# Rescheduling of the token-shift pre-scaling work: finer steps, driven from the projection generator, with the mix/projection call sequence rebalanced around routing

A Trainium2 kernel in Tile, reviewed for correctness before it was run.

## The reference

~~~python
import numpy as np
import jax
import jax.numpy as jnp
def _softmax(x, axis=-1):
    return jax.nn.softmax(x, axis=axis)
def _gelu(x):
    return jax.nn.gelu(x, approximate=True)
def _silu(x):
    return jax.nn.silu(x)
def _sigmoid(x):
    return jax.nn.sigmoid(x)
def _layernorm(x, axis=-1, eps=1e-05):
    m = jnp.mean(x, axis=axis, keepdims=True)
    v = jnp.var(x, axis=axis, keepdims=True)
    return (x - m) / jnp.sqrt(v + eps)
def _scatter_add(tgt, idx, src, axis=0):
    return tgt.at[idx].add(src)
def _segment_sum(src, seg, n):
    return jax.ops.segment_sum(src, seg, n)
kernel_name = 'mk_prb_d1_jaxref_r4_db5d02'
def setup_inputs(seed: int=0):
    np.random.seed(seed)
    _w = jnp.asarray
    def _L0_attn_setup():
        import jax, jax.numpy as jnp
        from jax import lax
        import numpy as np
        B, T, C = (8, 512, 256)
        ATT_SCALE = 1.0
        LN_EPS = 1e-05
        def _layernorm(x, g, b):
            mu = jnp.mean(x, axis=-1, keepdims=True)
            var = jnp.mean(jnp.square(x - mu), axis=-1, keepdims=True)
            return (x - mu) * lax.rsqrt(var + LN_EPS) * g + b
        def _wkv_scan(k, v, td):
            kT = jnp.swapaxes(k, 0, 1)
            vT = jnp.swapaxes(v, 0, 1)
            def step(carry, kv):
                num, den = carry
                kt, vt = kv
                den = den * td + kt
                num = num * td + kt * vt
                return ((num, den), num / (den + 1e-08))
            z = jnp.zeros((k.shape[0], k.shape[2]), dtype=k.dtype)
            _, wkvT = lax.scan(step, (z, z), (kT, vT))
            return jnp.swapaxes(wkvT, 0, 1)
        def _reference_tuple_inner(x, time_decay, time_mix_k, time_mix_v, time_mix_r, Wk, Wv, Wr, Wo, ln_g, ln_b):
            x = _layernorm(x, ln_g, ln_b)
            last_x = jnp.pad(x[:, :-1], ((0, 0), (1, 0), (0, 0)))
            k = (x * time_mix_k + last_x * (1.0 - time_mix_k)) @ Wk.T
            v = (x * time_mix_v + last_x * (1.0 - time_mix_v)) @ Wv.T
            r = (x * time_mix_r + last_x * (1.0 - time_mix_r)) @ Wr.T
            k = k * ATT_SCALE
            td = jnp.exp(time_decay)
            wkv = _wkv_scan(jnp.exp(k), v, td)
            out = jax.nn.sigmoid(r) * wkv @ Wo.T
            new_state = x[:, -1:]
            return (out, new_state)
        key = jax.random.key(seed)
        ks = jax.random.split(key, 10)
        scale = 1.0 / np.sqrt(C)
        x = jax.random.normal(ks[0], (B, T, C), dtype=jnp.float32)
        Wk = jax.random.normal(ks[1], (C, C), dtype=jnp.float32) * scale
        Wv = jax.random.normal(ks[2], (C, C), dtype=jnp.float32) * scale
        Wr = jax.random.normal(ks[3], (C, C), dtype=jnp.float32) * scale
        Wo = jax.random.normal(ks[4], (C, C), dtype=jnp.float32) * scale
        decay_init = jnp.linspace(0.1, 0.45, C, dtype=jnp.float32)
        time_decay = jnp.log(decay_init / (1.0 - decay_init))
        time_mix_k = jax.random.uniform(ks[5], (1, 1, C), dtype=jnp.float32) * 0.375
        time_mix_v = jax.random.uniform(ks[6], (1, 1, C), dtype=jnp.float32) * 0.5
        time_mix_r = jax.random.uniform(ks[7], (1, 1, C), dtype=jnp.float32) * 0.375
        ln_g = jnp.ones((C,), dtype=jnp.float32)
        ln_b = jnp.zeros((C,), dtype=jnp.float32)
        return {'x': x, 'time_decay': time_decay, 'time_mix_k': time_mix_k, 'time_mix_v': time_mix_v, 'time_mix_r': time_mix_r, 'Wk': Wk, 'Wv': Wv, 'Wr': Wr, 'Wo': Wo, 'ln_g': ln_g, 'ln_b': ln_b}
    _L0_attn_in = _L0_attn_setup()
    def _L0_ffn_setup():
        import jax, jax.numpy as jnp
        import numpy as np
        EMBED_DIM = 256
        NUM_EXPERTS = 8
        ACTIVE_EXPERTS = 2
        B, S = (2, 512)
        key = jax.random.key(seed)
        ks = jax.random.split(key, 8)
        D, E, H = (EMBED_DIM, NUM_EXPERTS, 4 * EMBED_DIM)
        sd = 1.0 / np.sqrt(D)
        sh = 1.0 / np.sqrt(H)
        x = jax.random.normal(ks[0], (B, S, D), dtype=jnp.float32)
        W1 = jax.random.uniform(ks[1], (E, D, H), jnp.float32, -sd, sd)
        b1 = jax.random.uniform(ks[2], (E, H), jnp.float32, -sd, sd)
        W2 = jax.random.uniform(ks[3], (E, H, D), jnp.float32, -sh, sh)
        b2 = jax.random.uniform(ks[4], (E, D), jnp.float32, -sh, sh)
        Wr = jax.random.uniform(ks[5], (D, E), jnp.float32, -sd, sd)
        br = jax.random.uniform(ks[6], (E,), jnp.float32, -sd, sd)
        return {'x': x, 'W1': W1, 'b1': b1, 'W2': W2, 'b2': b2, 'Wr': Wr, 'br': br}
    _L0_ffn_in = _L0_ffn_setup()
    _d = {'L0_attn_x': _L0_attn_in['x'], 'L0_attn_time_decay': _L0_attn_in['time_decay'], 'L0_attn_time_mix_k': _L0_attn_in['time_mix_k'], 'L0_attn_time_mix_v': _L0_attn_in['time_mix_v'], 'L0_attn_time_mix_r': _L0_attn_in['time_mix_r'], 'L0_attn_Wk': _L0_attn_in['Wk'], 'L0_attn_Wv': _L0_attn_in['Wv'], 'L0_attn_Wr': _L0_attn_in['Wr'], 'L0_attn_Wo': _L0_attn_in['Wo'], 'L0_attn_ln_g': _L0_attn_in['ln_g'], 'L0_attn_ln_b': _L0_attn_in['ln_b'], 'L0_ffn_W1': _L0_ffn_in['W1'], 'L0_ffn_b1': _L0_ffn_in['b1'], 'L0_ffn_W2': _L0_ffn_in['W2'], 'L0_ffn_b2': _L0_ffn_in['b2'], 'L0_ffn_Wr': _L0_ffn_in['Wr'], 'L0_ffn_br': _L0_ffn_in['br']}
    _x0 = _d['L0_attn_x']
    _d['L0_attn_x'] = jax.random.normal(jax.random.fold_in(jax.random.key(seed), 1), (2, 2048, 256), dtype=_x0.dtype)
    del _x0
    return _d
def reference(L0_attn_x, L0_attn_time_decay, L0_attn_time_mix_k, L0_attn_time_mix_v, L0_attn_time_mix_r, L0_attn_Wk, L0_attn_Wv, L0_attn_Wr, L0_attn_Wo, L0_attn_ln_g, L0_attn_ln_b, L0_ffn_W1, L0_ffn_b1, L0_ffn_W2, L0_ffn_b2, L0_ffn_Wr, L0_ffn_br):
    def _L0_attn_ref(x, time_decay, time_mix_k, time_mix_v, time_mix_r, Wk, Wv, Wr, Wo, ln_g, ln_b):
        import jax, jax.numpy as jnp
        from jax import lax
        import numpy as np
        B, T, C = (8, 512, 256)
        ATT_SCALE = 1.0
        LN_EPS = 1e-05
        def _layernorm(x, g, b):
            mu = jnp.mean(x, axis=-1, keepdims=True)
            var = jnp.mean(jnp.square(x - mu), axis=-1, keepdims=True)
            return (x - mu) * lax.rsqrt(var + LN_EPS) * g + b
        def _wkv_scan(k, v, td):
            kT = jnp.swapaxes(k, 0, 1)
            vT = jnp.swapaxes(v, 0, 1)
            def step(carry, kv):
                num, den = carry
                kt, vt = kv
                den = den * td + kt
                num = num * td + kt * vt
                return ((num, den), num / (den + 1e-08))
            z = jnp.zeros((k.shape[0], k.shape[2]), dtype=k.dtype)
            _, wkvT = lax.scan(step, (z, z), (kT, vT))
            return jnp.swapaxes(wkvT, 0, 1)
        def _reference_tuple_inner(x, time_decay, time_mix_k, time_mix_v, time_mix_r, Wk, Wv, Wr, Wo, ln_g, ln_b):
            x = _layernorm(x, ln_g, ln_b)
            last_x = jnp.pad(x[:, :-1], ((0, 0), (1, 0), (0, 0)))
            k = (x * time_mix_k + last_x * (1.0 - time_mix_k)) @ Wk.T
            v = (x * time_mix_v + last_x * (1.0 - time_mix_v)) @ Wv.T
            r = (x * time_mix_r + last_x * (1.0 - time_mix_r)) @ Wr.T
            k = k * ATT_SCALE
            td = jnp.exp(time_decay)
            wkv = _wkv_scan(jnp.exp(k), v, td)
            out = jax.nn.sigmoid(r) * wkv @ Wo.T
            new_state = x[:, -1:]
            return (out, new_state)
        return _reference_tuple_inner(x, time_decay, time_mix_k, time_mix_v, time_mix_r, Wk, Wv, Wr, Wo, ln_g, ln_b)[0]
    def _L0_ffn_ref(x, W1, b1, W2, b2, Wr, br):
        import jax, jax.numpy as jnp
        import numpy as np
        EMBED_DIM = 256
        NUM_EXPERTS = 8
        ACTIVE_EXPERTS = 2
        B, S = (2, 512)
        E, K = (NUM_EXPERTS, ACTIVE_EXPERTS)
        scores = jax.nn.relu(jnp.einsum('bsd,de->bse', x, Wr) + br)
        _, topk_idx = jax.lax.top_k(scores, K)
        mask = jnp.sum(jax.nn.one_hot(topk_idx, E, dtype=scores.dtype), axis=-2)
        masked = jnp.where(mask > 0, scores, -jnp.inf)
        router_weight = jax.nn.softmax(masked, axis=-1) * mask
        h = jax.nn.relu(jnp.einsum('bsd,edh->ebsh', x, W1) + b1[:, None, None, :])
        y = jnp.einsum('ebsh,ehd->ebsd', h, W2) + b2[:, None, None, :]
        out = jnp.einsum('bse,ebsd->bsd', router_weight, y)
        return out
    x = L0_attn_x
    xn = _layernorm(x, axis=-1)
    x = x + _L0_attn_ref(xn, L0_attn_time_decay, L0_attn_time_mix_k, L0_attn_time_mix_v, L0_attn_time_mix_r, L0_attn_Wk, L0_attn_Wv, L0_attn_Wr, L0_attn_Wo, L0_attn_ln_g, L0_attn_ln_b) + _L0_ffn_ref(xn, L0_ffn_W1, L0_ffn_b1, L0_ffn_W2, L0_ffn_b2, L0_ffn_Wr, L0_ffn_br)
    return x
_drawn_inputs = setup_inputs
def setup_inputs(seed=0):
    import zlib
    import numpy as np
    out = dict(_drawn_inputs(seed))
    spreads = {'L0_attn_ln_g': (1.0, 0.2), 'L0_attn_ln_b': (0.0, 0.1)}
    factors = {'L0_attn_time_mix_r': 2.734, 'L0_ffn_b1': 5.723, 'L0_ffn_b2': 4.651}
    for name, (base, spread) in spreads.items():
        noise = np.random.default_rng([zlib.crc32(name.encode()), seed]).standard_normal(out[name].shape)
        drawn = base * np.exp(spread * noise) if base else spread * noise
        out[name] = jnp.asarray(drawn.astype(out[name].dtype))
    for name, factor in factors.items():
        out[name] = (out[name] * factor).astype(out[name].dtype)
    return out
~~~

## The kernel before

This version passed the check below.

~~~python
from contextlib import ExitStack
import concourse.bass as bass
import concourse.tile as tile
from concourse import mybir
from concourse.bass import ts
from concourse.masks import make_identity
from concourse._compat import with_exitstack
F32 = mybir.dt.float32
BF16 = mybir.dt.bfloat16
F16 = mybir.dt.float16
I32 = mybir.dt.int32
AF = mybir.ActivationFunctionType
ALU = mybir.AluOpType
AX = mybir.AxisListType
PSUM = bass.MemoryType.PSUM
DRAM = bass.MemoryType.DRAM
SP = mybir.EngineType.SP
LN_EPS = 1e-5
DEN_EPS = 1e-8
FLT_MAX = 3.4028234663852886e38
@with_exitstack
def rwkv_moe_block(
    ctx: ExitStack,
    tc: tile.TileContext,
    x: bass.AP,
    time_decay: bass.AP,
    time_mix_k: bass.AP,
    time_mix_v: bass.AP,
    time_mix_r: bass.AP,
    wkT: bass.AP,
    wvT: bass.AP,
    wrT: bass.AP,
    woT: bass.AP,
    ln_g: bass.AP,
    ln_b: bass.AP,
    w1: bass.AP,
    b1: bass.AP,
    w2: bass.AP,
    b2: bass.AP,
    w_router: bass.AP,
    b_router: bass.AP,
    out: bass.AP,
):
    nc = tc.nc
    P = 128
    B, T, C = x.shape
    E, _, H = w1.shape
    K = 2
    NC = C // P
    NH = H // P
    TB = 512
    NS = TB // P
    NTOK = B * T
    NB = NTOK // TB
    BPS = T // TB
    NT = NTOK // P
    NU = K * NT + E - 1
    NPAIR = K * NT // 2
    NSING = NU - 2 * NPAIR
    NRARE = 2
    NW = NPAIR + NSING
    KMAX = (NU + 1) // 2
    NFULL = -((E * (2 * P - 1) - K * NTOK) // (2 * P))
    ROW = C + 2 * E
    HT = NT // 2
    EW = 32
    x_rows = x.rearrange("b t d -> (b t) d")
    x_t = x.rearrange("b (n p) d -> p (b n) d", p=P)
    out_rows = out.rearrange("b t d -> (b t) d")
    out_t = out.rearrange("b (n p) d -> p (b n) d", p=P)
    const = ctx.enter_context(tc.tile_pool(name="const", bufs=1))
    dram = ctx.enter_context(tc.tile_pool(name="dram", bufs=1, space=DRAM))
    small = ctx.enter_context(tc.tile_pool(name="small", bufs=2))
    kvr_pool = ctx.enter_context(tc.tile_pool(name="kvr", bufs=NB // 2))
    ps_h = ctx.enter_context(tc.tile_pool(name="ps_h", bufs=2, space=PSUM))
    ps_y = ctx.enter_context(tc.tile_pool(name="ps_y", bufs=2, space=PSUM))
    ps_a = ctx.enter_context(tc.tile_pool(name="ps_a", bufs=2, space=PSUM))
    ps_t = ctx.enter_context(tc.tile_pool(name="ps_t", bufs=2, space=PSUM))
    table = dram.tile([NTOK, ROW], F32, name="table")
    acc = dram.tile([NTOK + 2 * P, C], F32, name="acc")
    rare = dram.tile([NTOK + 2 * P, C], F32, name="rare")
    table_t = table.rearrange("(n p) r -> p n r", p=P)
    rare_t = rare[0:NTOK, :].rearrange("(n p) d -> p n d", p=P)
    acc_t = acc[0:NTOK, :].rearrange("(n p) d -> p n d", p=P)
    projecting = ctx.enter_context(ExitStack())
    mixes = projecting.enter_context(tc.tile_pool(name="mixes", bufs=6))
    routing = ctx.enter_context(ExitStack())
    xa_pool = routing.enter_context(tc.tile_pool(name="xa", bufs=1))
    rout = routing.enter_context(tc.tile_pool(name="rout", bufs=1))
    fronts = routing.enter_context(ExitStack())
    rpool = fronts.enter_context(tc.tile_pool(name="rpool", bufs=2, side="right"))
    xts = []
    def load_x(b):
        t = rpool.tile([P, NS, C], F32, tag="x", bufs=NB - 1, name=f"x_{b}")
        if b:
            nc.sync.dma_start(t, x_t[:, ts(b, NS), :])
        else:
            for i in (slice(0, 1), slice(1, 2), slice(2, NS)):
                nc.sync.dma_start(t[:, i, :], x_t[:, i, :])
        xts.append(t)
    load_x(0)
    NV = 6
    n_rows = E * NH + NV * NC
    rows = rpool.tile([n_rows, P], F32, bufs=1, name="rows")
    vectors = (
        time_decay,
        time_mix_k.rearrange("a b c -> (a b c)"),
        time_mix_v.rearrange("a b c -> (a b c)"),
        time_mix_r.rearrange("a b c -> (a b c)"),
        ln_g,
        ln_b,
    )
    nc.scalar.dma_start(rows[0 : E * NH, :], b1.rearrange("e (c p) -> (e c) p", p=P))
    for i, v in enumerate(vectors):
        r0 = E * NH + i * NC
        nc.scalar.dma_start(rows[r0 : r0 + NC, :], v.rearrange("(c p) -> c p", p=P))
    wr_sb = const.tile([P, NC, EW], F32, name="wr_sb")
    nc.gpsimd.memset(wr_sb, 0.0)
    nc.scalar.dma_start(wr_sb[:, :, 0:E], w_router.rearrange("(c p) e -> p c e", p=P))
    br_bc = const.tile([P, E], F32, name="br_bc")
    nc.scalar.dma_start(br_bc, b_router.rearrange("(a e) -> a e", a=1).to_broadcast([P, E]))
    attn_w = []
    for b, (nm, src) in zip((4, 5, 6, NB), (("wk", wkT), ("wv", wvT), ("wr", wrT), ("wo", woT))):
        while len(xts) < b:
            load_x(len(xts))
        t = const.tile([P, NC, C], F32, name=nm)
        nc.sync.dma_start(t, src.rearrange("(c p) o -> p c o", p=P))
        attn_w.append(t)
    wk_sb, wv_sb, wrr_sb, wo_sb = attn_w
    ident = const.tile([P, P], F32, name="ident")
    make_identity(nc, ident)
    power = rout.tile([P, HT], F32, name="power")
    nc.vector.memset(power, -0.5)
    prio = rout.tile([P, NT, E], F32, name="prio")
    for e in range(E):
        nc.vector.memset(prio[:, :, e : e + 1], float(E - e))
    den_eps = const.tile([P, 1], F32, name="den_eps")
    nc.vector.memset(den_eps, DEN_EPS)
    ones = const.tile([P, P], BF16, name="ones")
    nc.vector.memset(ones, 1.0)
    restart = rout.tile([P, E, NT], F32, name="restart")
    nc.vector.memset(restart, 1.0)
    nc.vector.memset(restart[:, :, 0:1], 0.0)
    restart3 = rout.tile([P, 3, E], F32, name="restart3")
    nc.vector.memset(restart3, 1.0)
    nc.vector.memset(restart3[:, :, 0:1], 0.0)
    rr_all = rout.tile([P, NT], F32, name="rr_all")
    ve_all = rout.tile([P, NT], F32, name="ve_all")
    sd2 = const.tile([P, NT], F32, name="sd2")
    sps = [ps_y.tile([P, HT, EW], F32, tag="py", name=f"sp{h}") for h in range(2)]
    rrs, mrrs, xaTs = [None] * NB, [None] * NB, [None] * NB
    mvs = [None] * NB
    def mk(nm, shape):
        return rpool.tile(shape, F32, bufs=1, name=nm)
    def stats(b, i0=0, i1=NS):
        if i0 == 0:
            mvs[b] = (mk(f"st_{b}", [P, NS, 6]), mk(f"mv_{b}", [P, NS, 2]))
        st, mv = mvs[b]
        for i in range(i0, i1):
            nc.vector.bn_stats(st[:, i, :], xts[b][:, i, :])
            nc.vector.bn_aggr(mv[:, i, :], st[:, i, :])
        if i1 < NS:
            return
        mean, var = mv[:, :, 0], mv[:, :, 1]
        at = ts(b, NS)
        w = mk(f"w_{b}", [P, NS])
        nc.gpsimd.tensor_scalar(w, var, 1.0 + LN_EPS, LN_EPS * LN_EPS, ALU.mult, ALU.add)
        rrs[b] = rr_all[:, at]
        nc.gpsimd.tensor_tensor(rrs[b], w, power[:, 0:NS], ALU.pow)
        nc.gpsimd.tensor_scalar(ve_all[:, at], var, LN_EPS, 0.0, ALU.add, ALU.add)
        mrrs[b] = (mean, mk(f"mrr_{b}", [P, NS]))
    def divisors(half):
        at = slice(half * HT, (half + 1) * HT)
        nc.gpsimd.tensor_tensor(rs[:, at], ve_all[:, at], power, ALU.pow)
    def undivided():
        inv_rr = rt("inv_rr", (P, NT))
        nc.vector.reciprocal(inv_rr, rr_all)
        nc.vector.tensor_tensor(sd2, rs, inv_rr, ALU.mult)
    x2s = [None] * NB
    def normed(b):
        xt = xts[b]
        mean, mrr = mrrs[b]
        nc.vector.scalar_tensor_tensor(mrr, mean, -1.0, rrs[b], ALU.mult, ALU.mult)
        x2 = x2s[b] = rpool.tile([P, NS, C], F32, tag="x2", bufs=3, name=f"x2_{b}")
        for t in range(NS):
            r, m = rrs[b][:, t : t + 1], mrr[:, t : t + 1]
            if t:
                nc.vector.tensor_scalar(x2[:, t, :], xt[:, t, :], r, m, ALU.mult, ALU.add)
            else:
                nc.scalar.activation(x2[:, t, :], xt[:, t, :], AF.Identity, bias=m, scale=r)
        nc.sync.dma_start(table_t[:, ts(b, NS), 0:C], x2)
    x2Ts = [None] * NB
    def turned(b):
        x2 = x2s[b]
        x2T = x2Ts[b] = rpool.tile([P, NC, TB], F32, tag="x2T", name=f"x2T_{b}")
        xaT = xaTs[b] = xa_pool.tile([P, NC, TB + 1], F32, name=f"xaT_{b}")
        if b % BPS == 0:
            nc.gpsimd.memset(xaT[:, :, 0:1], 0.0)
        else:
            nc.gpsimd.tensor_copy(xaT[:, :, 0:1], xaTs[b - 1][:, :, TB : TB + 1])
        tps = []
        for c in range(NC):
            tp = ps_t.tile([P, TB], F32, tag="pt", name=f"tp_{b}_{c}")
            for t in range(NS):
                nc.tensor.transpose(tp[:, ts(t, P)], x2[:, t, ts(c, P)], ident)
            tps.append(tp)
            if b:
                nc.scalar.copy(x2T[:, c, :], tp)
            nc.scalar.activation(
                xaT[:, c, 1 : TB + 1], tp, AF.Identity, bias=vec(5, c), scale=vec(4, c)
            )
        if b == 0:
            for c in range(NC):
                nc.scalar.copy(x2T[:, c, :], tps[c])
    s8s = [None] * NB
    def scored(b):
        p8 = ps_a.tile([P, P], F32, tag="pa", name=f"p8_{b}")
        for c in range(NC):
            for t in range(NS):
                nc.tensor.matmul(
                    p8[t * EW : (t + 1) * EW, :], wr_sb[:, c, :], x2Ts[b][:, c, ts(t, P)],
                    start=(c == 0), stop=(c == NC - 1), skip_group_check=True,
                    tile_position=(0, t * EW),
                )
        s8s[b] = rpool.tile([P, P], F32, tag="s8", name=f"s8_{b}")
        nc.scalar.copy(s8s[b], p8)
    def routed(b):
        i = b * NS % HT
        sp = sps[b * NS // HT][:, i : i + NS, :]
        nc.tensor.transpose(sp.rearrange("p t e -> p (t e)"), s8s[b], ident)
    blends = [[] for _ in range(NB)]
    NDX = 3
    ahead = []
    def preparer():
        for b in range(NDX, NB):
            for i in range(3):
                m = mixes.tile([P, NC, TB], F32, tag="mix", name=f"mix{i}_{b}")
                for c in range(NC):
                    nc.scalar.activation(
                        m[:, c, :], xaTs[b][:, c, 0:TB], AF.Copy, scale=unmixed[:, i, c : c + 1]
                    )
                ahead.append(m)
                yield
    preparing = preparer()
    def prepare(n):
        for _ in range(n):
            next(preparing)
    def blender():
        for b in range(NB):
            now, last = xaTs[b][:, :, 1 : TB + 1], xaTs[b][:, :, 0:TB]
            if b < NDX:
                dx = mixes.tile([P, NC, TB], F32, tag="dx", bufs=1, name=f"dx_{b}")
                for c in (slice(0, 1), slice(1, NC)) if b == 0 else (slice(0, NC),):
                    nc.vector.tensor_tensor(dx[:, c, :], now[:, c, :], last[:, c, :], ALU.subtract)
            for i in range(3):
                if b < NDX:
                    m = mixes.tile([P, NC, TB], F32, tag="mix", name=f"mix{i}_{b}")
                    by, other = dx, last
                else:
                    m = ahead.pop(0)
                    by, other = now, m
                for c in range(NC):
                    nc.vector.scalar_tensor_tensor(
                        m[:, c, :], by[:, c, :], vec(1 + i, c), other[:, c, :],
                        ALU.mult, ALU.add,
                    )
                blends[b].append(m)
                yield
    blending = blender()
    def mix(n):
        for _ in range(n):
            next(blending)
    kvr = [None] * NB
    def pieces():
        for b in range(NB):
            pool = kvr_pool if b < NB // 2 else kvr_late
            kvr[b] = pool.tile([P, 3, NC, TB], F32, tag="kvr", name=f"kvr_{b}")
            for i, (w, f, sign) in enumerate(
                ((wk_sb, AF.Exp, 1.0), (wv_sb, AF.Copy, 1.0), (wrr_sb, AF.Exp, -1.0))
            ):
                for o in range(NC):
                    m = blends[b][i]
                    p = ps_a.tile([P, TB], F32, tag="pa", name=f"p{i}_{b}_{o}")
                    for c in range(NC):
                        nc.tensor.matmul(
                            p, w[:, c, ts(o, P)], m[:, c, :], start=(c == 0), stop=(c == NC - 1)
                        )
                    nc.scalar.activation(kvr[b][:, i, o, :], p, f, scale=sign)
                    yield
    projected = pieces()
    def some(n):
        for _ in range(n):
            next(projected)
    def rt(nm, shape=(P, NT, E), dtype=F32, tag=None):
        return rout.tile(list(shape), dtype, tag=tag or nm, name=nm)
    rs = rt("rs", (P, NT))
    score, rest, cand = rt("score"), rt("rest"), rt("cand")
    hot1, hot2 = rt("hot1"), rt("hot2")
    m1, m2, top = rt("m1", (P, NT)), rt("m2", (P, NT)), rt("top", (P, NT))
    hot = rt("hot", (P, E, NT), BF16)
    def bt(ap, n=NT):
        return ap.unsqueeze(2).to_broadcast([P, n, E])
    def be(ap):
        return ap.unsqueeze(2).to_broadcast([P, E, NT])
    def first_best(s, m, h):
        nc.vector.tensor_reduce(m, s, AX.X, ALU.max)
        nc.vector.tensor_tensor(cand, s, bt(m), ALU.is_equal)
        nc.vector.tensor_tensor(cand, cand, prio, ALU.mult)
        nc.vector.tensor_reduce(top, cand, AX.X, ALU.max)
        nc.vector.tensor_tensor(h, cand, bt(top), ALU.is_equal)
    def best_two():
        for half in range(2):
            t = slice(half * HT, (half + 1) * HT)
            nc.vector.tensor_tensor(
                score[:, t, :], sps[half][:, :, 0:E], bt(sd2[:, t], HT), ALU.mult
            )
        nc.vector.tensor_tensor(
            score, score, br_bc.unsqueeze(1).to_broadcast([P, NT, E]), ALU.add
        )
        nc.vector.tensor_scalar_max(score, score, 0.0)
        first_best(score, m1, hot1)
        flat = "p t e -> p (t e)"
        nc.vector.scalar_tensor_tensor(
            rest.rearrange(flat), hot1.rearrange(flat), -FLT_MAX, score.rearrange(flat),
            ALU.mult, ALU.add,
        )
        first_best(rest, m2, hot2)
        nc.vector.tensor_tensor(hot.rearrange("p e t -> p t e"), hot1, hot2, ALU.add)
    order = ctx.enter_context(tc.manual_schedule())
    idle = rpool.tile([P, TB], BF16, bufs=1, name="idle")
    nc.vector.memset(idle, 0.0)
    warm = ps_h.tile([P, TB], F32, tag="ph", name="warm")
    def keep_warm(n):
        for _ in range(n):
            nc.tensor.matmul(warm, idle[:, 0:P], idle, start=True, stop=True)
    keep_warm(13)
    stats(0)
    stats(1, 0, 2)
    normed(0)
    colp = ps_t.tile([P, n_rows], F32, tag="pt", name="colp")
    nc.tensor.transpose(colp, rows, ident[:n_rows, :n_rows])
    cols = const.tile([P, n_rows], F32, name="cols")
    nc.scalar.copy(cols, colp)
    b1cols = dram.tile([E, P, NH], F32, name="b1cols")
    def vec(i, c):
        j = E * NH + i * NC + c
        return cols[:, j : j + 1]
    td = const.tile([P, NC], F32, name="td")
    unmixed = const.tile([P, 3, NC], F32, name="unmixed")
    stats(1, 2, NS)
    keep_warm(4)
    turned(0)
    mix(1)
    upper = const.tile([P, P], BF16, name="upper")
    nc.gpsimd.memset(upper, 1.0)
    nc.gpsimd.affine_select(
        out=upper, in_=upper, compare_op=ALU.is_gt, fill=0.0, base=0,
        pattern=[[1, P]], channel_multiplier=-1,
    )
    def count(nm, n, dtype=F32, base=0, step=1, chan=0, pool=rout):
        t = pool.tile([P, n], dtype, name=nm)
        nc.gpsimd.iota(
            t, [[step, n]], base=base, channel_multiplier=chan,
            allow_small_or_imprecise_dtypes=True,
        )
        return t
    CH = 8
    def ramp(nm, n):
        t = rout.tile([P, n, 2], F16, name=nm)
        nc.gpsimd.iota(
            t, [[1, n], [0, 2]], base=0, channel_multiplier=0,
            allow_small_or_imprecise_dtypes=True,
        )
        return t
    lo_iota, hi_iota = ramp("lo_iota", P), ramp("hi_iota", NU)
    e_iota = count("e_iota", E)
    k_iota = count("k_iota", KMAX)
    u_iota = count("u_iota", NSING, base=2 * NPAIR)
    token = rout.tile([P, NT], F16, name="token")
    for i in range(2):
        nc.gpsimd.iota(
            token[:, i * HT : (i + 1) * HT], [[P, HT]], base=(-NTOK // 2, 1)[i],
            channel_multiplier=1, allow_small_or_imprecise_dtypes=True,
        )
    rest_row = rout.tile([P, NU], F32, name="rest_row")
    nc.gpsimd.iota(
        rest_row[:, 0 : NU - 1].rearrange("p (a b) -> p a b", b=2), [[0, NU // 2], [P, 2]],
        base=NTOK, channel_multiplier=1, allow_small_or_imprecise_dtypes=True,
    )
    nc.gpsimd.iota(
        rest_row[:, NU - 1 : NU], [[0, 1]], base=NTOK, channel_multiplier=1,
        allow_small_or_imprecise_dtypes=True,
    )
    less = rout.tile([P, NU], F32, name="less")
    nc.gpsimd.tensor_scalar(less, rest_row, float(-NTOK // 2), 0.0, ALU.add, ALU.add)
    zero = rpool.tile([P, C], F32, bufs=1, name="zero")
    nc.gpsimd.memset(zero, 0.0)
    normed(1)
    keep_warm(8)
    some(2)
    turned(1)
    nc.scalar.activation(td, cols[:, E * NH : E * NH + NC], AF.Exp)
    mix(2)
    some(2)
    scored(0)
    stats(2)
    stats(3)
    normed(2)
    some(1)
    routed(0)
    scored(1)
    turned(2)
    mix(1)
    some(1)
    routed(1)
    normed(3)
    mix(1)
    some(1)
    turned(3)
    scored(2)
    some(1)
    stats(4)
    mix(1)
    normed(4)
    some(1)
    routed(2)
    turned(4)
    scored(3)
    stats(5)
    stats(6)
    divisors(0)
    normed(5)
    some(1)
    routed(3)
    turned(5)
    some(1)
    scored(4)
    stats(7)
    normed(6)
    some(1)
    routed(4)
    turned(6)
    scored(5)
    normed(7)
    divisors(1)
    mix(1)
    some(1)
    routed(5)
    turned(7)
    scored(6)
    mix(2)
    nc.vector.tensor_scalar(
        unmixed.rearrange("p a c -> p (a c)"),
        cols[:, E * NH + NC : E * NH + 4 * NC], -1.0, 1.0, ALU.mult, ALU.add,
    )
    prepare(2)
    some(1)
    scored(7)
    routed(6)
    mix(1)
    some(1)
    routed(7)
    undivided()
    best_two()
    nc.sync.dma_start(
        b1cols.rearrange("e p h -> p e h"),
        cols[:, 0 : E * NH].rearrange("p (e h) -> p e h", e=E),
    )
    nc.sync.dma_start(acc[0:NTOK, :], x_rows)
    for i in range(2):
        nc.sync.dma_start(acc[NTOK + i * P : NTOK + (i + 1) * P, :], zero)
    fronts.close()
    kvr_late = ctx.enter_context(tc.tile_pool(name="kvr_late", bufs=NB // 2, side="right"))
    some(5)
    pre = ps_t.tile([P, 2, E * NT], F32, tag="pt", name="pre")
    hot_flat = hot.rearrange("p e t -> p (e t)")
    nc.tensor.matmul(pre[:, 0, :], upper, hot_flat, start=True, stop=True)
    nc.tensor.matmul(pre[:, 1, :], ones, hot_flat, start=True, stop=True)
    diff = rt("diff", (P, NT))
    nc.gpsimd.tensor_tensor(diff, m2, m1, ALU.subtract)
    e2 = rt("e2", (P, NT))
    nc.scalar.activation(e2, diff, AF.Exp)
    tot = rt("tot", (P, NT))
    nc.gpsimd.tensor_scalar(tot, e2, 1.0, 0.0, ALU.add, ALU.add)
    prepare(2)
    mix(3)
    some(4)
    cum = rt("cum", (P, E, NT))
    cum_flat = cum.rearrange("p e t -> p (e t)")
    nc.vector.tensor_tensor_scan(
        cum_flat, restart.rearrange("p e t -> p (e t)"), pre[:, 1, :], 0.0, ALU.mult, ALU.add
    )
    ni = rt("ni", (P, 3, E), I32)
    nc.vector.tensor_copy(ni[:, 0, :], cum[:, :, NT - 1])
    rank = rt("rank", (P, E, NT))
    rank_flat = rank.rearrange("p e t -> p (e t)")
    nc.vector.tensor_tensor(rank_flat, cum_flat, pre[:, 1, :], ALU.subtract)
    nc.vector.tensor_scalar(ni[:, 1, :], ni[:, 0, :], 8, None, ALU.logical_shift_right)
    nc.vector.tensor_scalar(ni[:, 2, :], ni[:, 0, :], 2 * P - 1, None, ALU.bitwise_and)
    nc.vector.tensor_tensor(rank_flat, rank_flat, pre[:, 0, :], ALU.add)
    fhs = rt("fhs", (P, 3, E))
    rem = rt("rem", (P, E))
    nc.vector.tensor_copy(fhs[:, 0, :], ni[:, 1, :])
    nc.vector.tensor_copy(rem, ni[:, 2, :])
    g1 = rt("g1", (P, NT))
    nc.vector.reciprocal(g1, tot)
    nc.vector.tensor_scalar(fhs[:, 1, :], rem, float(P + 1), None, ALU.is_ge)
    nc.vector.scalar_tensor_tensor(
        fhs[:, 2, :], rem, 1.0, fhs[:, 1, :], ALU.is_ge, ALU.subtract
    )
    fcum = rt("fcum", (P, 3, E))
    nc.vector.tensor_tensor_scan(
        fcum.rearrange("p a e -> p (a e)"), restart3.rearrange("p a e -> p (a e)"),
        fhs.rearrange("p a e -> p (a e)"), 0.0, ALU.mult, ALU.add,
    )
    fbef = rt("fbef", (P, 3, E))
    nc.vector.tensor_tensor(fbef, fcum, fhs, ALU.subtract)
    full = fcum[:, 0, E - 1 : E]
    base_h = rt("base_h", (P, E))
    nc.vector.tensor_scalar(base_h, fbef[:, 1, :], full, float(2 * P), ALU.add, ALU.mult)
    pairs = rt("pairs", (P, 1))
    nc.vector.tensor_tensor(pairs, full, fcum[:, 1, E - 1 : E], ALU.add)
    pairs_p = rt("pairs_p", (P, 1))
    nc.vector.tensor_scalar(pairs_p, pairs, float(P), None, ALU.mult)
    at_s = rt("at_s", (P, E))
    nc.vector.tensor_scalar(at_s, fbef[:, 2, :], pairs, float(P), ALU.add, ALU.mult)
    base_s = rt("base_s", (P, E))
    nc.vector.tensor_scalar(base_s, at_s, float(NPAIR * P), pairs_p, ALU.min, ALU.max)
    nc.vector.tensor_tensor(base_s, base_s, at_s, ALU.add)
    base_f = rt("base_f", (P, E))
    nc.vector.tensor_scalar(base_f, fbef[:, 0, :], float(2 * P), None, ALU.mult)
    thr = rt("thr", (P, E))
    nc.vector.tensor_scalar(thr, fhs[:, 0, :], float(2 * P), None, ALU.mult)
    nc.vector.tensor_tensor(base_h, base_h, base_s, ALU.subtract)
    nc.vector.tensor_tensor(base_h, base_h, fhs[:, 1, :], ALU.mult)
    nc.vector.tensor_tensor(base_h, base_h, base_s, ALU.add)
    delta = rt("delta", (P, E))
    nc.vector.scalar_tensor_tensor(
        delta, fcum[:, 0, :], float(-2 * P), base_h, ALU.mult, ALU.add
    )
    prepare(2)
    mix(1)
    some(2)
    pos = rt("pos", (P, E, NT))
    nc.vector.tensor_tensor(pos, rank, be(thr), ALU.is_ge)
    nc.vector.tensor_tensor(pos, pos, be(delta), ALU.mult)
    nc.vector.tensor_tensor(pos, pos, rank, ALU.add)
    nc.vector.tensor_tensor(pos, pos, be(base_f), ALU.add)
    mix(1)
    some(2)
    prepare(2)
    g2 = rt("g2", (P, NT))
    nc.gpsimd.tensor_tensor(g2, e2, g1, ALU.mult)
    r1, r2 = rt("r1", tag="cum"), rt("r2", tag="rank")
    nc.gpsimd.tensor_tensor(r1, hot1, bt(g1), ALU.mult)
    nc.gpsimd.tensor_tensor(r2, hot2, bt(g2), ALU.mult)
    rw = rt("rw", (P, NT, 2 * E))
    nc.gpsimd.tensor_tensor(rw[:, :, 0:E], r2, r1, ALU.add)
    nc.gpsimd.tensor_copy(rw[:, :, E : 2 * E], bt(sd2))
    nc.sync.dma_start(table_t[:, :, C:ROW], rw)
    posk = rt("posk", (P, K, NT))
    for k, h in enumerate((hot1, hot2)):
        at = rt(f"at{k}", tag=("score", "rest")[k])
        nc.vector.tensor_tensor(at, pos.rearrange("p e t -> p t e"), h, ALU.mult)
        nc.vector.tensor_reduce(posk[:, k, :], at, AX.X, ALU.add)
    posi = rt("posi", (P, K * NT), I32)
    nc.vector.tensor_copy(posi, posk.rearrange("p k t -> p (k t)"))
    half = rt("half", (P, 2, K * NT), I32)
    nc.vector.tensor_scalar(half[:, 0, :], posi, P - 1, None, ALU.bitwise_and)
    nc.vector.tensor_scalar(half[:, 1, :], posi, 7, None, ALU.logical_shift_right)
    lohi = rt("lohi", (P, 2, K * NT), F16)
    nc.vector.tensor_copy(lohi, half)
    lo, hi = lohi[:, 0, :], lohi[:, 1, :]
    mix(1)
    some(2)
    whose_i = const.tile([P, NW], I32, name="whose_i")
    rarely = const.tile([P, 1], I32, name="rarely")
    mine = const.tile([P, NW, E], F32, name="mine")
    def holds(nm, places, limits):
        n, k = places.shape[1], limits.shape[1]
        c = rt(f"{nm}_c", (P, n, k))
        nc.vector.tensor_tensor(
            c, places.unsqueeze(2).to_broadcast([P, n, k]),
            limits.unsqueeze(1).to_broadcast([P, n, k]), ALU.is_ge,
        )
        r = rt(f"{nm}_r", (P, n))
        nc.vector.tensor_reduce(r, c, AX.X, ALU.add)
        return r
    whose = rt("whose", (P, NW))
    def experts_of_places():
        limits = rt("limits", (P, 3, E))
        nc.vector.tensor_copy(limits[:, 0, :], fcum[:, 0, :])
        nc.vector.tensor_scalar(limits[:, 1, :], fcum[:, 1, :], full, None, ALU.add)
        nc.vector.tensor_scalar(limits[:, 2, :], fcum[:, 2, :], pairs, None, ALU.add)
        by_pair = holds("by_pair", k_iota, limits.rearrange("p a e -> p (a e)"))
        nth = rt("nth", (P, NSING))
        taken = rt("taken", (P, 1))
        nc.vector.tensor_scalar(taken, pairs, float(NPAIR), pairs, ALU.max, ALU.add)
        nc.vector.tensor_scalar(nth, u_iota, taken, None, ALU.subtract)
        by_single = holds("by_single", nth, fcum[:, 2, :])
        for i, n in enumerate((full, pairs)):
            after = rt(f"after{i}", (P, KMAX))
            nc.vector.tensor_scalar(after, k_iota, n, float(-E), ALU.is_ge, ALU.mult)
            nc.vector.tensor_tensor(by_pair, by_pair, after, ALU.add)
        nc.vector.tensor_copy(whose[:, 0:NPAIR], by_pair[:, 0:NPAIR])
        split = rt("split", (P, NSING))
        nc.vector.tensor_scalar(split, nth, 0.0, None, ALU.is_lt)
        n = KMAX - NPAIR
        part = rt("part", (P, 2 * n))
        nc.vector.tensor_copy(
            part.rearrange("p (a b) -> p a b", b=2),
            by_pair[:, NPAIR:KMAX].unsqueeze(2).to_broadcast([P, n, 2]),
        )
        part = part[:, 0:NSING]
        nc.vector.tensor_tensor(part, part, by_single, ALU.subtract)
        nc.vector.tensor_tensor(part, part, split, ALU.mult)
        nc.vector.tensor_tensor(whose[:, NPAIR:NW], part, by_single, ALU.add)
        nc.vector.tensor_scalar_min(whose, whose, float(E - 1))
        nc.vector.tensor_copy(whose_i, whose)
    def experts_later():
        last = rt("last", (P, 2))
        nc.vector.tensor_scalar(last[:, 0:1], fcum[:, 2, E - 1 : E], pairs, None, ALU.add)
        nc.vector.tensor_scalar(
            last[:, 1:2], last[:, 0:1], float(NPAIR), pairs, ALU.min, ALU.max
        )
        nc.vector.tensor_scalar(
            last[:, 0:1], last[:, 0:1], last[:, 1:2], float(NRARE - NU), ALU.add, ALU.add
        )
        nc.vector.tensor_scalar_max(rarely, last[:, 0:1], 0.0)
        nc.vector.tensor_tensor(
            mine, whose.unsqueeze(2).to_broadcast([P, NW, E]),
            e_iota.unsqueeze(1).to_broadcast([P, NW, E]), ALU.is_equal,
        )
    inv = ps_y.tile([P, NU], F32, tag="py", name="inv")
    opool = routing.enter_context(tc.tile_pool(name="opool", bufs=3))
    MIX, SOME = (0, 1, 0, 1, 0, 1, 0, 1), (1, 1, 1, 2, 1, 1, 1, 0)
    for i0 in range(0, K * NT, CH):
        tables = []
        for nm, n, src, ramp2 in (("a", P, lo, lo_iota), ("b", NU, hi, hi_iota)):
            t = opool.tile([P, CH // 2, n, 2], F16, tag=f"oh_{nm}", name=f"oh_{nm}_{i0}")
            nc.vector.tensor_tensor(
                t,
                ramp2.unsqueeze(1).to_broadcast([P, CH // 2, n, 2]),
                src[:, i0 : i0 + CH].rearrange("p (a b) -> p a b", b=2).unsqueeze(2)
                .to_broadcast([P, CH // 2, n, 2]),
                ALU.is_equal,
            )
            tables.append(t)
        a, bq = tables
        bt_ = opool.tile([P, CH // 2, NU, 2], F16, tag="oh_t", name=f"oh_t_{i0}")
        t0 = i0 % NT
        nc.vector.tensor_tensor(
            bt_, bq,
            token[:, t0 : t0 + CH].rearrange("p (a b) -> p a b", b=2).unsqueeze(2)
            .to_broadcast([P, CH // 2, NU, 2]),
            ALU.mult,
        )
        prepare(MIX[i0 // CH])
        mix(MIX[i0 // CH])
        for i in range(CH):
            nc.tensor.matmul(
                inv, a[:, i // 2, :, i % 2], bt_[:, i // 2, :, i % 2],
                start=(i0 + i == 0), stop=(i0 + i == K * NT - 1),
            )
        some(SOME[i0 // CH])
    empty = rt("empty", (P, NU))
    nc.vector.scalar_tensor_tensor(empty, inv, 0.0, less, ALU.is_equal, ALU.mult)
    row = rt("row", (P, NU))
    nc.vector.tensor_scalar(row, inv, 0.0, None, ALU.is_gt)
    nc.vector.tensor_tensor(row, inv, row, ALU.subtract)
    into = const.tile([P, NU], I32, name="into")
    nc.vector.scalar_tensor_tensor(into, row, float(NTOK // 2), empty, ALU.add, ALU.add)
    frm = const.tile([P, NU], I32, name="frm")
    nc.vector.tensor_scalar_min(frm, into, float(NTOK - 1))
    experts_of_places()
    prepare(3)
    mix(4)
    experts_later()
    routing.close()
    gpool = ctx.enter_context(tc.tile_pool(name="gpool", bufs=4, side="right"))
    wpool = ctx.enter_context(tc.tile_pool(name="wpool", bufs=2, side="right"))
    before, carry = {}, {}
    def scans(b, o):
        first = b % BPS == 0
        ek, v = kvr[b][:, 0, o, :], kvr[b][:, 1, o, :]
        decay = td[:, o : o + 1].to_broadcast([P, TB])
        last = [0.0, 0.0] if first else carry[o]
        d = a1.tile([P, TB], F32, tag=f"den{o}", name=f"den_{b}_{o}")
        n = a1.tile([P, TB], F32, tag=f"num{o}", name=f"num_{b}_{o}")
        nc.vector.tensor_tensor_scan(d, decay, ek, last[0], ALU.mult, ALU.add)
        kv = a1.tile([P, TB], F32, tag="kv", name=f"kv_{b}_{o}")
        nc.vector.tensor_tensor(kv, ek, v, ALU.mult)
        nc.vector.tensor_tensor_scan(n, decay, kv, last[1], ALU.mult, ALU.add)
        before[o] = (d, n)
        if (b + 1) % BPS:
            carry[o] = []
            for i, t in enumerate((d, n)):
                c = small.tile([P, 1], F32, tag=f"last{o}{i}", name=f"last{i}_{b}_{o}")
                nc.vector.tensor_copy(c, t[:, TB - 1 : TB])
                carry[o].append(c)
    zs = {}
    def gated(b, o):
        if o == 0:
            zs[b] = a1.tile([P, NC, TB], F32, tag="z", name=f"z_{b}")
        d, n = before[o]
        er = kvr[b][:, 2, o, :]
        dn = a1.tile([P, TB], F32, tag="dn", name=f"dn_{b}_{o}")
        nc.scalar.activation(dn, d, AF.Identity, bias=den_eps)
        nc.vector.scalar_tensor_tensor(dn, er, 1.0, dn, ALU.add, ALU.mult)
        nc.vector.reciprocal(dn, dn)
        nc.vector.tensor_tensor(zs[b][:, o, :], n, dn, ALU.mult)
    def attended(b):
        z = zs[b]
        o_sb = a1.tile([P, NS, C], F32, tag="o_sb", name=f"o_sb_{b}")
        for t in range(NS):
            op = ps_a.tile([P, C], F32, tag="pa", name=f"op_{b}_{t}")
            for c in range(NC):
                nc.tensor.matmul(
                    op, z[:, c, ts(t, P)], wo_sb[:, c, :], start=(c == 0), stop=(c == NC - 1)
                )
            nc.scalar.copy(o_sb[:, t, :], op)
        return o_sb
    seq = []
    for i in range(NPAIR - NFULL):
        seq.append(NPAIR - 1 - i)
        if i < NSING - NRARE:
            seq.append(NPAIR + i)
    SW = len(seq)
    seq += list(range(NFULL - 1, -1, -1))
    NSTEP = len(seq)
    seq += list(range(NW - NRARE, NW))
    assert len(seq) == NW
    def units(w):
        return [2 * w, 2 * w + 1] if w < NPAIR else [NPAIR + w]
    weights, rows_of, xTs, gates = {}, {}, {}, {}
    def expert_of(s):
        w = seq[s]
        return nc.values_load(
            whose_i[0:1, w : w + 1], engines=[SP], min_val=0, max_val=E - 1,
            skip_runtime_bounds_check_because="held to the experts by a minimum above",
        )
    def load_first(s):
        ev = expert_of(s)
        b1_sb = wpool.tile([P, NH], F32, tag="b1", bufs=3, name=f"b1_{s}")
        nc.sync.dma_start(b1_sb, b1cols[bass.ds(ev, 1)].rearrange("a p h -> p (a h)"))
        w1_sb = wpool.tile([P, NC, H], F32, tag="w1", bufs=3, name=f"w1_{s}")
        nc.sync.dma_start(w1_sb, w1[bass.ds(ev, 1)].rearrange("a (c p) h -> p (a c) h", p=P))
        weights[s, 1] = (w1_sb, b1_sb)
    def load_second(s):
        ev = expert_of(s)
        b2_sb = wpool.tile([P, C], F32, tag="b2", name=f"b2_{s}")
        nc.sync.dma_start(b2_sb, b2[bass.ds(ev, 1), :].to_broadcast([P, C]))
        w2_sb = wpool.tile([P, NH, C], F32, tag="w2", name=f"w2_{s}")
        nc.sync.dma_start(w2_sb, w2[bass.ds(ev, 1)].rearrange("a (c p) d -> p (a c) d", p=P))
        weights[s, 2] = (w2_sb, b2_sb)
    def gather(s):
        rows_of[s] = []
        for i, u in enumerate(units(seq[s])):
            g = gpool.tile([P, ROW], F32, tag=f"xg{i}", name=f"xg_{s}_{i}")
            nc.gpsimd.indirect_dma_start(
                out=g, out_offset=None, in_=table,
                in_offset=bass.IndirectOffsetOnAxis(ap=frm[:, u : u + 1], axis=0),
                bounds_check=NTOK - 1,
            )
            rows_of[s].append(g)
    def unnorm(s):
        for g in rows_of[s]:
            nc.vector.tensor_scalar(
                g[:, 0:C], g[:, 0:C], g[:, C + E : C + E + 1], None, ALU.mult
            )
    def gate(s):
        gates[s] = []
        for i, g in enumerate(rows_of[s]):
            gm = small.tile([P, E], F32, tag=f"gm{i}", name=f"gm_{s}_{i}")
            nc.vector.tensor_tensor(gm, g[:, C : C + E], mine[:, seq[s], :], ALU.mult)
            g1_ = small.tile([P, 1], F32, tag=f"gate{i}", bufs=3, name=f"gate_{s}_{i}")
            nc.vector.tensor_reduce(g1_, gm, AX.X, ALU.add)
            gates[s].append(g1_)
    def turn(s):
        n = len(rows_of[s]) * P
        xp = ps_t.tile([P, NC, n], F32, tag="pt", name=f"xp_{s}")
        for i, g in enumerate(rows_of[s]):
            for c in range(NC):
                nc.tensor.transpose(xp[:, c, ts(i, P)], g[:, ts(c, P)], ident)
        xT = xTs[s] = gpool.tile([P, NC, n], F32, tag="xT", bufs=2, name=f"xT_{s}")
        nc.vector.tensor_copy(xT, xp)
    def first_product(s):
        w1_sb, b1_sb = weights[s, 1]
        xT = xTs[s]
        n = xT.shape[2]
        hs = []
        for j in range(NH):
            hp = ps_h.tile([P, n], F32, tag="ph", name=f"hp_{s}_{j}")
            for c in range(NC):
                nc.tensor.matmul(
                    hp, w1_sb[:, c, ts(j, P)], xT[:, c, :], start=(c == 0), stop=(c == NC - 1)
                )
            h = hpool.tile([P, 2 * P], F32, tag="h", name=f"h_{s}_{j}")
            nc.scalar.activation(h[:, 0:n], hp, AF.Relu, bias=b1_sb[:, j : j + 1])
            hs.append(h)
        return hs
    def second_product(s, hs, i):
        w2_sb, b2_sb = weights[s, 2]
        u = units(seq[s])[i]
        yp = ps_y.tile([P, C], F32, tag="py", name=f"yp_{s}_{i}")
        for j in range(NH):
            nc.tensor.matmul(
                yp, hs[j][:, ts(i, P)], w2_sb[:, j, :], start=(j == 0), stop=(j == NH - 1)
            )
        y = ypool.tile([P, C], F32, tag="y", name=f"y_{s}_{i}")
        if s == NSTEP - 1:
            nc.vector.scalar_tensor_tensor(y, yp, gates[s][i], b2g[i], ALU.mult, ALU.add)
        else:
            nc.vector.tensor_tensor(y, yp, b2_sb, ALU.add)
            nc.vector.tensor_scalar(y, y, gates[s][i], None, ALU.mult)
        to, last = (out_rows, NTOK - 1)
        if not SW <= s < NSTEP:
            to, last = (acc if s < SW else rare), NTOK + 2 * P - 1
        return nc.gpsimd.indirect_dma_start(
            out=to, out_offset=bass.IndirectOffsetOnAxis(ap=into[:, u : u + 1], axis=0),
            in_=y, in_offset=None, bounds_check=last, compute_op=ALU.add,
        )
    gather(0)
    gather(1)
    gather(2)
    load_first(0)
    load_second(0)
    load_first(1)
    some(8)
    unnorm(0)
    turn(0)
    some(2)
    gate(0)
    unnorm(1)
    gate(1)
    projecting.close()
    a1 = ctx.enter_context(tc.tile_pool(name="a1", bufs=1))
    hpool = ctx.enter_context(tc.tile_pool(name="hpool", bufs=2 * NH))
    ypool = ctx.enter_context(tc.tile_pool(name="ypool", bufs=5))
    turns = 0
    b2g = []
    for s in range(NSTEP):
        if s != SW:
            if s + 1 < NSTEP:
                load_second(s + 1)
            if s + 2 < NSTEP:
                load_first(s + 2)
        if s + 3 < NSTEP:
            gather(s + 3)
        hs = first_product(s)
        b = NB
        if len(units(seq[s])) == 2:
            b, o = divmod(turns, NC)
            turns += 1
            if o == 0 and 1 <= b <= NB:
                o_sb = attended(b - 1)
                to = (acc_t if s < SW else out_t)[:, ts(b - 1, NS), :]
                nc.gpsimd.dma_start(to, o_sb, accum_op=ALU.add)
        if b < NB:
            scans(b, o)
        if s + 1 < NSTEP:
            turn(s + 1)
        if b < NB:
            gated(b, o)
        if s == NSTEP - 1:
            for i in range(len(units(seq[s]))):
                t = a1.tile([P, C], F32, tag=f"b2g{i}", name=f"b2g_{i}")
                nc.vector.tensor_scalar(t, weights[s, 2][1], gates[s][i], None, ALU.mult)
                b2g.append(t)
        adds = [second_product(s, hs, i) for i in range(len(units(seq[s])))]
        if len(adds) == 2:
            tc.declare_no_dep(
                adds[1].ins, adds[0].ins.name,
                reason="a pair's two units hold different tokens",
            )
        if s + 2 < NSTEP:
            unnorm(s + 2)
            gate(s + 2)
        if s == SW - 1:
            load_second(s + 2)
            load_first(s + 3)
            nc.sync.dma_start(out_rows, acc[0:NTOK, :])
    taken = nc.values_load(
        rarely[0:1, 0:1], min_val=0, max_val=NRARE,
        skip_runtime_bounds_check_because="counted above",
    )
    with tc.If(taken > 0):
        nil = a1.tile([P, NS, C], F32, tag="o_sb", name="nil")
        nc.vector.memset(nil, 0.0)
        for b in range(NB):
            nc.sync.dma_start(rare_t[:, ts(b, NS), :], nil)
        nc.sync.dma_start(rare[NTOK : NTOK + P, :], nil[:, 0, :])
        nc.sync.dma_start(rare[NTOK + P : NTOK + 2 * P, :], nil[:, 0, :])
        for s in range(NSTEP, NW):
            load_first(s)
            load_second(s)
            gather(s)
            unnorm(s)
            gate(s)
            turn(s)
            second_product(s, first_product(s), 0)
        for b in range(NB):
            more = a1.tile([P, NS, C], F32, tag="o_sb", name=f"more_{b}")
            nc.sync.dma_start(more, rare_t[:, ts(b, NS), :])
            nc.gpsimd.dma_start(out_t[:, ts(b, NS), :], more, accum_op=ALU.add)
_P = "L0_attn_"
_F = "L0_ffn_"
_INS = [
    _P + "x", _P + "time_decay", _P + "time_mix_k", _P + "time_mix_v", _P + "time_mix_r",
    _P + "Wk", _P + "Wv", _P + "Wr", _P + "Wo", _P + "ln_g", _P + "ln_b",
    _F + "W1", _F + "b1", _F + "W2", _F + "b2", _F + "Wr", _F + "br",
]
_TRANSPOSED = {_P + "Wk", _P + "Wv", _P + "Wr", _P + "Wo"}
def kernel(**inputs):
    import numpy as _np
    import concourse.bacc as _bacc
    import concourse.tile as _tile
    from concourse import mybir as _mybir
    from concourse.bass_utils import run_bass_kernel_spmd as _run
    nc = _bacc.Bacc("TRN2", target_bir_lowering=False, num_devices=1)
    arrays, args = {}, []
    for name in _INS:
        a = _np.asarray(inputs[name])
        a = _np.ascontiguousarray(a.T if name in _TRANSPOSED else a)
        arrays[f"in_{name}_dram"] = a
        args.append(
            nc.dram_tensor(
                f"in_{name}_dram", a.shape, _mybir.dt.from_np(a.dtype), kind="ExternalInput"
            ).ap()
        )
    shape = _np.asarray(inputs[_P + "x"]).shape
    o = nc.dram_tensor("out_0_dram", shape, _mybir.dt.float32, kind="ExternalOutput").ap()
    with _tile.TileContext(nc) as tc:
        rwkv_moe_block(tc, *args, o)
    r = _run(nc, [arrays], core_ids=[0])
    return r.results[0]["out_0_dram"]
~~~

## The change

The ScalarE pre-scaling of the shifted activations for blocks 3 to 7 used to be issued in bursts by explicit `prepare(n)` calls. The change splits it into one-chunk steps and issues one step after each projection piece once the first twelve pieces are done, so ScalarE alternates between evacuating PSUM and preparing mixes. The `unmixed` coefficients move forward so they are ready before the first such step. Four projection pieces also move from the expert prologue to the tail of routing.

~~~diff
--- before.py
+++ after.py
@@ -238,14 +238,12 @@
                 for c in range(NC):
                     nc.scalar.activation(
                         m[:, c, :], xaTs[b][:, c, 0:TB], AF.Copy, scale=unmixed[:, i, c : c + 1]
                     )
-                ahead.append(m)
-                yield
+                    if c == NC - 1:
+                        ahead.append(m)
+                    yield
     preparing = preparer()
-    def prepare(n):
-        for _ in range(n):
-            next(preparing)
     def blender():
         for b in range(NB):
             now, last = xaTs[b][:, :, 1 : TB + 1], xaTs[b][:, :, 0:TB]
             if b < NDX:
@@ -270,9 +268,11 @@
     def mix(n):
         for _ in range(n):
             next(blending)
     kvr = [None] * NB
+    NFIRST = 12
     def pieces():
+        done = 0
         for b in range(NB):
             pool = kvr_pool if b < NB // 2 else kvr_late
             kvr[b] = pool.tile([P, 3, NC, TB], F32, tag="kvr", name=f"kvr_{b}")
             for i, (w, f, sign) in enumerate(
@@ -285,8 +285,11 @@
                         nc.tensor.matmul(
                             p, w[:, c, ts(o, P)], m[:, c, :], start=(c == 0), stop=(c == NC - 1)
                         )
                     nc.scalar.activation(kvr[b][:, i, o, :], p, f, scale=sign)
+                    done += 1
+                    if done > NFIRST:
+                        next(preparing, None)
                     yield
     projected = pieces()
     def some(n):
         for _ in range(n):
@@ -349,8 +352,12 @@
     unmixed = const.tile([P, 3, NC], F32, name="unmixed")
     stats(1, 2, NS)
     keep_warm(4)
     turned(0)
+    nc.vector.tensor_scalar(
+        unmixed.rearrange("p a c -> p (a c)"),
+        cols[:, E * NH + NC : E * NH + 4 * NC], -1.0, 1.0, ALU.mult, ALU.add,
+    )
     mix(1)
     upper = const.tile([P, P], BF16, name="upper")
     nc.gpsimd.memset(upper, 1.0)
     nc.gpsimd.affine_select(
@@ -448,13 +455,8 @@
     routed(5)
     turned(7)
     scored(6)
     mix(2)
-    nc.vector.tensor_scalar(
-        unmixed.rearrange("p a c -> p (a c)"),
-        cols[:, E * NH + NC : E * NH + 4 * NC], -1.0, 1.0, ALU.mult, ALU.add,
-    )
-    prepare(2)
     some(1)
     scored(7)
     routed(6)
     mix(1)
@@ -481,9 +483,8 @@
     e2 = rt("e2", (P, NT))
     nc.scalar.activation(e2, diff, AF.Exp)
     tot = rt("tot", (P, NT))
     nc.gpsimd.tensor_scalar(tot, e2, 1.0, 0.0, ALU.add, ALU.add)
-    prepare(2)
     mix(3)
     some(4)
     cum = rt("cum", (P, E, NT))
     cum_flat = cum.rearrange("p e t -> p (e t)")
@@ -537,9 +538,8 @@
     delta = rt("delta", (P, E))
     nc.vector.scalar_tensor_tensor(
         delta, fcum[:, 0, :], float(-2 * P), base_h, ALU.mult, ALU.add
     )
-    prepare(2)
     mix(1)
     some(2)
     pos = rt("pos", (P, E, NT))
     nc.vector.tensor_tensor(pos, rank, be(thr), ALU.is_ge)
@@ -547,9 +547,8 @@
     nc.vector.tensor_tensor(pos, pos, rank, ALU.add)
     nc.vector.tensor_tensor(pos, pos, be(base_f), ALU.add)
     mix(1)
     some(2)
-    prepare(2)
     g2 = rt("g2", (P, NT))
     nc.gpsimd.tensor_tensor(g2, e2, g1, ALU.mult)
     r1, r2 = rt("r1", tag="cum"), rt("r2", tag="rank")
     nc.gpsimd.tensor_tensor(r1, hot1, bt(g1), ALU.mult)
@@ -654,9 +653,8 @@
             token[:, t0 : t0 + CH].rearrange("p (a b) -> p a b", b=2).unsqueeze(2)
             .to_broadcast([P, CH // 2, NU, 2]),
             ALU.mult,
         )
-        prepare(MIX[i0 // CH])
         mix(MIX[i0 // CH])
         for i in range(CH):
             nc.tensor.matmul(
                 inv, a[:, i // 2, :, i % 2], bt_[:, i // 2, :, i % 2],
@@ -672,10 +670,13 @@
     nc.vector.scalar_tensor_tensor(into, row, float(NTOK // 2), empty, ALU.add, ALU.add)
     frm = const.tile([P, NU], I32, name="frm")
     nc.vector.tensor_scalar_min(frm, into, float(NTOK - 1))
     experts_of_places()
-    prepare(3)
-    mix(4)
+    mix(2)
+    some(2)
+    mix(1)
+    some(2)
+    mix(1)
     experts_later()
     routing.close()
     gpool = ctx.enter_context(tc.tile_pool(name="gpool", bufs=4, side="right"))
     wpool = ctx.enter_context(tc.tile_pool(name="wpool", bufs=2, side="right"))
@@ -825,9 +826,9 @@
     gather(2)
     load_first(0)
     load_second(0)
     load_first(1)
-    some(8)
+    some(4)
     unnorm(0)
     turn(0)
     some(2)
     gate(0)
~~~

## The check

The check is the build for the chip, then a run in the instruction-level simulator with its race detector on. The run must end, and the outputs must be finite and agree with the reference within bounds. The ways it can end:

A. it passes
B. a data race: two accesses to the same memory (SBUF, PSUM or DRAM) that nothing orders, a PSUM bank conflict among them
C. a semaphore race: a wait that different increments can meet, or an increment or clear that is not ordered with a wait and can change what the wait sees
D. deadlock or hang: instructions wait on each other for ever, whether the build finds the cycle, the simulator stops, or the run times out
E. NaN or inf turns up in an output or on the way
F. wrong values: finite, but they differ from the reference by more than the check allows
G. a read of memory that was never written or still holds another tile's data, or an access out of bounds
H. the build refuses the kernel: no space, an operand or instruction that the hardware rules do not allow, or a check of the builder such as low-precision accumulation
I. the chip stops the program with an error

## The review, before the run

The arithmetic does not change, so the risk lies in issue order. A blend may be popped before it is prepared, a `mix` slot may be reused while a later piece still reads it, a generator may run out, or a pool may close too early. Let S count pieces, M blends, and Q half-steps of `preparer`, with Q = max(0, S−12).

**Generator totals.** The `some` calls sum to S=15 before `some(5)`, then 20, 24, 26, 28 and 30. The loop's `SOME` gives 38, the two new `some(2)` calls give 42, and `some(4)` plus `some(2)` give 48 = 8·6. The `mix` calls sum to 10, 13, 14, 15 and 16, then 20 after the loop and 24 after 2+1+1. `preparer` has 5·3·2 = 30 steps and is asked 36 times; `next(preparing, None)` absorbs the last six. All six `prepare` call sites are gone, so no name dangles.

**`ahead.pop(0)` on an empty list.** This deserves the least trust, because supply now depends on S.
- M=10 comes after S=14, so Q=2 and mix0_3 is complete.
- `mix(3)` (M=11..13) comes at S=20, Q=8. Four tiles are complete and one is popped, leaving exactly three.
- M=14, 15 and 16 come at S=24, 26 and 28, with 6, 7 and 8 complete against 5, 6 and 7 needed.
- In the loop, M=17 at S=31 (9 complete, 8 needed), M=18 at S=33 (10, 9), M=19 at S=36 (12, 10) and M=20 at S=38 (13, 11).
- After the loop, `mix(2)` needs 13 and has 13. The next `mix(1)` at S=40 needs 14 and has 14. The last at S=42 needs 15 and has 15.

Some margins are zero, but none is negative. The append is guarded by `if c == NC - 1`, so no half-written tile is popped.

**Pieces against blends.** Piece S needs M ≥ ⌊(S−1)/2⌋+1. Tight points include S=11 (M=6), 13 (7), 31 (16), 33 (17), 35 (18) and 37 (19). All hold.

**Slots of tag `mix`, bufs=6.** First-write order is now mix0_0 to mix0_2 (indices 0–6), mix0_3 (7), mix1_2, mix2_2 (8, 9), then mix1_3 onward. Tile n needs tile n−6 fully read earlier in program order.
- Index 7, written at S=13, needs mix1_0, last read at S=4.
- Indices 8 and 9 need mix2_0 and mix0_1, last read at S=6 and 8.
- Index 12 at S=19 needs mix0_2 (S=14). Index 13 at S=21 needs mix0_3 (S=20, the closest).
- Index 17 at S=29 needs mix2_3 (S=24), 20 at S=35 needs mix2_4 (S=30), 22 at S=39 needs mix1_5 (S=34), and 23 at S=41 needs mix2_5 (S=36).

Every wait points backwards under `tc.manual_schedule()`, so the build finds no slot cycle. A tile's two halves are both written by ScalarE in order, after the same release.

**Sources of the new steps.** The first step reads `xaTs[3]` at S=13, after `turned(3)`. Block 4 starts at S=19, after `turned(7)`. Column 0 is filled by the GpSimd copy or memset in `turned`. `unmixed` is allocated and `cols` copied before the moved `tensor_scalar`; slice 66:72 holds the three mix vectors. No unwritten read arises.

**Pool lifetimes.** The last `xaTs` accesses are Q=30 and M=24, both before `routing.close()`. A 31st `next` only ends the loops. Pieces 43–48 read `mixes` before `projecting.close()`. `kvr[4]` is first needed at S=25, after `kvr_late` opens. SBUF use is unchanged.

**PSUM and synchronisation.** Pieces still rotate through two `pa` banks. `inv` stays in `ps_y`, and the moved pieces do not touch its bank. No manual semaphore, DMA or `declare_no_dep` changes; Tile derives the ScalarE→VectorE→TensorE ordering from tile accesses.

**Numerics.** The operations and operands are the same, only earlier or later; dtypes and scales are untouched.

Chances: A 94%, B 1%, C 0.5%, D 1.5%, E 0.5%, F 1%, G 0.5%, H 1%, I 0%.

Forecast: A

## The result

The version passed the check. It also gave the right result on a Trainium2 chip.

## An earlier try

An earlier version of this change read memory that it had not written, or went out of bounds:

~~~text
RuntimeError: Attempt to read data for sbuf tensor unmixed_225 (id: 51) accessed memory that's uninitialized
~~~

From that version to this one:

~~~diff
--- before.py
+++ after.py
@@ -353,6 +353,10 @@
     stats(1, 2, NS)
     keep_warm(4)
     turned(0)
+    nc.vector.tensor_scalar(
+        unmixed.rearrange("p a c -> p (a c)"),
+        cols[:, E * NH + NC : E * NH + 4 * NC], -1.0, 1.0, ALU.mult, ALU.add,
+    )
     mix(1)
     upper = const.tile([P, P], BF16, name="upper")
     nc.gpsimd.memset(upper, 1.0)
@@ -452,10 +456,6 @@
     turned(7)
     scored(6)
     mix(2)
-    nc.vector.tensor_scalar(
-        unmixed.rearrange("p a c -> p (a c)"),
-        cols[:, E * NH + NC : E * NH + 4 * NC], -1.0, 1.0, ALU.mult, ALU.add,
-    )
     some(1)
     scored(7)
     routed(6)
~~~

## Which parts matter

Each of these was run through the same check:

- the change without its part at lines 242 to 247 (from `ahead.append(m)`) of the kernel before: deadlocked ("DeadlockException: Deadlock detected! / Tile mix2_5_835 (needed by I-836, InstActivation from kernel.py::239) is waiting for a slot of tag 'mix' of pool 'mixes' (bufs=6); all of that tag's slots are held by mix0_4_784, mix0_5_806, mix1_4_791, mix1_5_813, mix2_3_749, mix2_4_798. / Tile p2_3_1_852 (needed by I-853, InstMatmult from kernel.py::287) is waiting for a slot of tag 'pa' of pool 'ps_a' (bufs=2); all of that tag's slots are held by p1_3_1_838, p2_3_0_845.")
- the change without its part at lines 274 to 289 (from `def pieces():`) of the kernel before: was refused by the build ("IndexError: pop from empty list /   line 930, in kernel: rwkv_moe_block(tc, *args, o) /   line 457, in rwkv_moe_block: mix(1)")

## Why

**Counting.** S is the number of projection pieces issued, M the number of blends, Q the number of `preparer` steps. With `if done > NFIRST: next(preparing, None)` and `NFIRST = 12`, Q = max(0, S−12).

**Pace against the six `mix` slots.** `yield` now stands inside the chunk loop, so a tile takes two steps.
- The k-th prepared tile gets its first write just after piece 11+2k and is last read by piece 18+2k.
- From k = 8 on, the tile six back is k−6, last read by piece 6+2k, five pieces earlier in the code, so a slot is free by then.
- The closest case by this count is mix1_4: written after piece 21, while the tile six back, mix0_3, is last read by piece 20. The count is stricter than Tile, which gives out any free slot: mix1_2 and mix2_2 are last read by pieces 16 and 18, so mix1_4 does not depend on mix0_3.
- Every wait therefore points backwards in the code.

The run without the `preparer` part shows the slip. There one step makes a whole tile, so tile k is written after piece 12+k.
- Code order: mix2_5 (k = 9) is first written after piece 21. Its slot would come from mix2_3, whose last reader is p2_3_1, piece 24. Waiter first, release later.
- mix2_5 waits for mix2_3. p2_3_1 waits for a `pa` slot, held by p1_3_1 and p2_3_0 (pieces 22 and 23).
- p1_3_1 is emptied by a ScalarE `activation` that stands behind mix2_5's write. `tc.manual_schedule()` keeps ScalarE's instructions in the order written, so the circle closes.
- The message names exactly these tiles. The holders mix2_3 to mix1_5 are the six tiles written just before mix2_5.
- Counting the tiles still unread in code order, mix0_5 and mix1_5 already waited forward, from piece 19 to piece 20 and from piece 20 to piece 22. The two `pa` slots let TensorE run that far ahead; they did not stretch to piece 24. That is a reading of the holder list.

**Supply of `ahead.pop(0)`.** Blends 1–9 serve blocks 0–2, so blend 10 is the first to pop. It comes at S = 14, Q = 2, with one finished tile for one pop. The margin is again zero at M = 13 (S = 20, four tiles) and at M = 22, 23 and 24 (S = 38, 40 and 42, with 13, 14 and 15 tiles). The run without the `pieces` part had nothing driving `preparing` and stopped with "pop from empty list" at a `mix(1)`; by the count that is blend 10. `NFIRST = 13`, or the last two `mix(1)` calls without the `some(2)` before each, would also pop an empty list (not run). `if c == NC - 1` keeps a half-written tile out of the list.

**`unmixed` before its first reader.** The first step follows piece 13, issued by the `some(1)` just before `routed(5)`. The earlier try wrote `unmixed` later, after `turned(7)`, `scored(6)` and `mix(2)`, and the simulator reported `unmixed_225` "uninitialized". The passing version writes it right after `turned(0)`, when `nc.scalar.copy(cols, colp)` has already been issued. The error does not name the reading instruction; the count does.

**Totals and pool ends.** `preparer` has 30 steps and is asked 36 times; the default in `next(preparing, None)` absorbs the last six. Step 30 falls at piece 42 and blend 24 follows, both before `routing.close()`. Pieces 43–48 are issued by the `some(4)` and `some(2)` before `projecting.close()`.

**Not settled.** No run leaves out the new `some(2)` calls, changes `NFIRST`, or removes the default in `next`. Nothing shown says whether the new schedule is faster, or how close the values lie to the bounds.

## On a chip

A simulator pass alone would leave the real engine timing open. The result states that this version was also right on a Trainium2 chip, which closes the question for that run. Nothing shown gives chip timing.

## The review in hindsight

The forecast was right. Two pieces of counting decided it: the supply table ("Some margins are zero, but none is negative") and the slot list ending in "Every wait points backwards". The runs with a part left out failed on these two, supply at the first pop and slots at mix2_5. The line "The first step reads `xaTs[3]` at S=13", with `unmixed` allocated and `cols` copied before the moved `tensor_scalar`, covers the fault of the earlier try.

The review put the least trust in the empty `ahead` list. That was a fair choice, since supply has zero margin at several blends. The slot order also depends on S and deserved equal rank: by the review's count against the tile six back, which is stricter than Tile's free slots, its closest case has one piece to spare, and a step twice as large deadlocks. The review counted that margin ("Index 13 at S=21 needs mix0_3 (S=20, the closest)") but did not say that the half-tile step is what creates it.

## What to carry to other kernels

When explicit calls to a producer are replaced by a step tied to another generator, recount three things against the new driver: items ready at each pop, the first step against the write of everything it reads, and each slot's last reader against the write that reuses it. Treat the size of one step as part of the slot budget; here a whole tile per step deadlocked where half a tile passed. A wait for a reader that stands later in the code is the warning sign, above all when the waiter's in-order engine must also empty the PSUM slots which that reader needs.
